# Hand-over from the key/value phase to the attention phase: store waits moved across the boundary, and the first query tile prepared one step earlier

A Trainium2 kernel in raw Bass, reviewed for correctness before it was run.

## The reference

~~~python
import numpy as np
import jax
import jax.numpy as jnp
def _softmax(x, axis=-1):
    return jax.nn.softmax(x, axis=axis)
def _gelu(x):
    return jax.nn.gelu(x, approximate=True)
def _silu(x):
    return jax.nn.silu(x)
def _sigmoid(x):
    return jax.nn.sigmoid(x)
def _layernorm(x, axis=-1, eps=1e-05):
    m = jnp.mean(x, axis=axis, keepdims=True)
    v = jnp.var(x, axis=axis, keepdims=True)
    return (x - m) / jnp.sqrt(v + eps)
def _scatter_add(tgt, idx, src, axis=0):
    return tgt.at[idx].add(src)
def _segment_sum(src, seg, n):
    return jax.ops.segment_sum(src, seg, n)
kernel_name = 'mk_xattn_ffn_d1_seqx_r4_16de3d'
def setup_inputs(seed: int=0):
    np.random.seed(seed)
    _w = jnp.asarray
    def _rec_inputs():
        import jax
        import jax.numpy as jnp
        _rk = jax.random.key(seed)
        x = -0.0002928 + 1 * jax.random.normal(jax.random.fold_in(_rk, 1), (4, 512, 512), jnp.float32)
        _lenS = 512 - jax.random.randint(jax.random.fold_in(_rk, 7), (4,), 0, max(1, 512 // 4) + 1, jnp.int32)
        _lenS2 = 1024 - jax.random.randint(jax.random.fold_in(_rk, 8), (4,), 0, max(1, 1024 // 4) + 1, jnp.int32)
        _ctx_2048P = jax.random.normal(jax.random.fold_in(_rk, 11), (4, 16, 512), jnp.float32)
        _ctx_2048c = jax.random.dirichlet(jax.random.fold_in(_rk, 511), 0.3 * jnp.ones((16,), jnp.float32), (4, 1024))
        _ctx_2048t = jnp.einsum('bsk,bkd->bsd', _ctx_2048c, _ctx_2048P)
        _ctx_2048t = _ctx_2048t * jax.lax.rsqrt(jnp.mean(jnp.square(_ctx_2048t)) + 1e-12) * 0.953939
        ctx_2048 = 4.13588e-05 + 0.999923 * (_ctx_2048t + 0.3 * jax.random.normal(jax.random.fold_in(_rk, 611), (4, 1024, 512), jnp.float32))
        _validS = jnp.arange(512)[None, :] < _lenS[:, None]
        _validS2 = jnp.arange(1024)[None, :] < _lenS2[:, None]
        _causal = jnp.tril(jnp.ones((512, 512), dtype=bool))
        mask_1xSxS2_ff0 = jnp.where(jnp.ones((1, 512, 1024), dtype=bool), 0.0, -1000000000.0).astype(jnp.float32)
        return (x, ctx_2048, mask_1xSxS2_ff0)
    x, ctx_2048, mask_1xSxS2_ff0 = _rec_inputs()
    def _L0_xattn_setup():
        import jax, jax.numpy as jnp
        import numpy as np
        H = 512
        NH = 16
        NKV = 4
        HD = 128
        GROUPS = NH // NKV
        EPS = 1e-06
        B, S, SE = (1, 512, 1024)
        def _rmsnorm(x, w, eps=EPS):
            xf = x.astype(jnp.float32)
            var = jnp.mean(xf * xf, axis=-1, keepdims=True)
            return (xf * jax.lax.rsqrt(var + eps)).astype(x.dtype) * w
        key = jax.random.key(seed)
        ks = jax.random.split(key, 12)
        sc = 0.02
        return {'hidden_states': jax.random.normal(ks[0], (B, S, H), jnp.float32), 'encoder_hidden_states': jax.random.normal(ks[1], (B, SE, H), jnp.float32), 'attention_mask': jnp.zeros((B, S, SE), jnp.float32), 'Wq': jax.random.normal(ks[2], (H, NH * HD), jnp.float32) * sc, 'bq': jax.random.normal(ks[3], (NH * HD,), jnp.float32) * sc, 'Wk': jax.random.normal(ks[4], (H, NKV * HD), jnp.float32) * sc, 'bk': jax.random.normal(ks[5], (NKV * HD,), jnp.float32) * sc, 'Wv': jax.random.normal(ks[6], (H, NKV * HD), jnp.float32) * sc, 'bv': jax.random.normal(ks[7], (NKV * HD,), jnp.float32) * sc, 'Wo': jax.random.normal(ks[8], (NH * HD, H), jnp.float32) * sc, 'qn_w': jnp.ones((HD,), jnp.float32), 'kn_w': jnp.ones((HD,), jnp.float32)}
    _L0_xattn_all = _L0_xattn_setup()
    _L0_xattn_in = {k: v for k, v in _L0_xattn_all.items() if k in ('Wq', 'bq', 'Wk', 'bk', 'Wv', 'bv', 'Wo', 'qn_w', 'kn_w')}
    del _L0_xattn_all
    def _L0_ffn_setup():
        import jax, jax.numpy as jnp
        import numpy as np
        EPS = 1e-05
        RMS_EPS = 1e-06
        def _rmsnorm(x):
            return x * jax.lax.rsqrt(jnp.mean(x * x, axis=-1, keepdims=True) + RMS_EPS)
        def _act_quant(x):
            scale = 127.0 / jnp.clip(jnp.max(jnp.abs(x), axis=-1, keepdims=True), EPS)
            q = jnp.round(jnp.clip(x * scale, -128.0, 127.0)) / scale
            return x + jax.lax.stop_gradient(q - x)
        def _weight_quant(w):
            scale = 1.0 / jnp.clip(jnp.mean(jnp.abs(w)), EPS)
            q = jnp.round(jnp.clip(w * scale, -1.0, 1.0)) / scale
            return w + jax.lax.stop_gradient(q - w)
        def _bitlinear(x, w):
            xq = _act_quant(_rmsnorm(x))
            wq = _weight_quant(w)
            return jnp.einsum('bsi,oi->bso', xq, wq)
        key = jax.random.key(seed)
        k1, k2, k3, k4 = jax.random.split(key, 4)
        B, S, D, F = (2, 512, 512, 2048)
        x = jax.random.normal(k1, (B, S, D), dtype=jnp.float32)
        w_gate = jax.random.normal(k2, (F, D), dtype=jnp.float32) * 0.02
        w_up = jax.random.normal(k3, (F, D), dtype=jnp.float32) * 0.02
        w_down = jax.random.normal(k4, (D, F), dtype=jnp.float32) * 0.02
        return {'x': x, 'w_gate': w_gate, 'w_up': w_up, 'w_down': w_down}
    _L0_ffn_all = _L0_ffn_setup()
    _L0_ffn_in = {k: v for k, v in _L0_ffn_all.items() if k in ('w_gate', 'w_up', 'w_down')}
    del _L0_ffn_all
    return {'x': x, 'ctx_2048': ctx_2048, 'mask_1xSxS2_ff0': mask_1xSxS2_ff0, 'L0_xattn_Wq': _L0_xattn_in['Wq'], 'L0_xattn_bq': _L0_xattn_in['bq'], 'L0_xattn_Wk': _L0_xattn_in['Wk'], 'L0_xattn_bk': _L0_xattn_in['bk'], 'L0_xattn_Wv': _L0_xattn_in['Wv'], 'L0_xattn_bv': _L0_xattn_in['bv'], 'L0_xattn_Wo': _L0_xattn_in['Wo'], 'L0_xattn_qn_w': _L0_xattn_in['qn_w'], 'L0_xattn_kn_w': _L0_xattn_in['kn_w'], 'L0_ffn_w_gate': _L0_ffn_in['w_gate'], 'L0_ffn_w_up': _L0_ffn_in['w_up'], 'L0_ffn_w_down': _L0_ffn_in['w_down']}
def reference(x, ctx_2048, mask_1xSxS2_ff0, L0_xattn_Wq, L0_xattn_bq, L0_xattn_Wk, L0_xattn_bk, L0_xattn_Wv, L0_xattn_bv, L0_xattn_Wo, L0_xattn_qn_w, L0_xattn_kn_w, L0_ffn_w_gate, L0_ffn_w_up, L0_ffn_w_down):
    import jax
    import jax.numpy as jnp
    def _L0_xattn_ref(hidden_states, encoder_hidden_states, attention_mask, Wq, bq, Wk, bk, Wv, bv, Wo, qn_w, kn_w):
        import jax, jax.numpy as jnp
        import numpy as np
        H = 512
        NH = 16
        NKV = 4
        HD = 128
        GROUPS = NH // NKV
        EPS = 1e-06
        B, S, SE = (1, 512, 1024)
        def _rmsnorm(x, w, eps=EPS):
            xf = x.astype(jnp.float32)
            var = jnp.mean(xf * xf, axis=-1, keepdims=True)
            return (xf * jax.lax.rsqrt(var + eps)).astype(x.dtype) * w
        b, s, _ = hidden_states.shape
        se = encoder_hidden_states.shape[1]
        q = (hidden_states @ Wq + bq).reshape(b, s, NH, HD).transpose(0, 2, 1, 3)
        k = (encoder_hidden_states @ Wk + bk).reshape(b, se, NKV, HD).transpose(0, 2, 1, 3)
        v = (encoder_hidden_states @ Wv + bv).reshape(b, se, NKV, HD).transpose(0, 2, 1, 3)
        k = jnp.repeat(k, GROUPS, axis=1)
        v = jnp.repeat(v, GROUPS, axis=1)
        q = _rmsnorm(q, qn_w)
        k = _rmsnorm(k, kn_w)
        scale = 1.0 / np.sqrt(HD).astype(np.float32)
        scores = jnp.einsum('bhsd,bhed->bhse', q, k) * scale
        scores = scores + attention_mask[:, None, :, :]
        probs = jax.nn.softmax(scores.astype(jnp.float32), axis=-1).astype(q.dtype)
        out = jnp.einsum('bhse,bhed->bhsd', probs, v)
        out = out.transpose(0, 2, 1, 3).reshape(b, s, NH * HD)
        return out @ Wo
    def _L0_ffn_ref(x, w_gate, w_up, w_down):
        import jax, jax.numpy as jnp
        import numpy as np
        EPS = 1e-05
        RMS_EPS = 1e-06
        def _rmsnorm(x):
            return x * jax.lax.rsqrt(jnp.mean(x * x, axis=-1, keepdims=True) + RMS_EPS)
        def _act_quant(x):
            scale = 127.0 / jnp.clip(jnp.max(jnp.abs(x), axis=-1, keepdims=True), EPS)
            q = jnp.round(jnp.clip(x * scale, -128.0, 127.0)) / scale
            return x + jax.lax.stop_gradient(q - x)
        def _weight_quant(w):
            scale = 1.0 / jnp.clip(jnp.mean(jnp.abs(w)), EPS)
            q = jnp.round(jnp.clip(w * scale, -1.0, 1.0)) / scale
            return w + jax.lax.stop_gradient(q - w)
        def _bitlinear(x, w):
            xq = _act_quant(_rmsnorm(x))
            wq = _weight_quant(w)
            return jnp.einsum('bsi,oi->bso', xq, wq)
        gate = jax.nn.silu(_bitlinear(x, w_gate))
        up = _bitlinear(x, w_up)
        return _bitlinear(gate * up, w_down)
    x = x + _L0_xattn_ref(_layernorm(x, axis=-1), ctx_2048, mask_1xSxS2_ff0, L0_xattn_Wq, L0_xattn_bq, L0_xattn_Wk, L0_xattn_bk, L0_xattn_Wv, L0_xattn_bv, L0_xattn_Wo, L0_xattn_qn_w, L0_xattn_kn_w)
    x = x + _L0_ffn_ref(_layernorm(x, axis=-1), L0_ffn_w_gate, L0_ffn_w_up, L0_ffn_w_down)
    return x
_drawn_inputs = setup_inputs
def setup_inputs(seed=0):
    import zlib
    import numpy as np
    out = dict(_drawn_inputs(seed))
    spreads = {'L0_xattn_qn_w': (1.0, 0.2), 'L0_xattn_kn_w': (1.0, 0.2)}
    factors = {'L0_xattn_bq': 4.019, 'L0_xattn_bk': 6.485}
    for name, (base, spread) in spreads.items():
        noise = np.random.default_rng([zlib.crc32(name.encode()), seed]).standard_normal(out[name].shape)
        drawn = base * np.exp(spread * noise) if base else spread * noise
        out[name] = jnp.asarray(drawn.astype(out[name].dtype))
    for name, factor in factors.items():
        out[name] = (out[name] * factor).astype(out[name].dtype)
    return out
~~~

## The kernel before

This version passed the check below.

Parts that the change does not touch are left out, as marked.

~~~python
from contextlib import ExitStack
import concourse.bass as bass
from concourse import mybir
F32 = mybir.dt.float32
F32R = mybir.dt.float32r
BF16 = mybir.dt.bfloat16
ALU = mybir.AluOpType
ACT = mybir.ActivationFunctionType
AX_X = mybir.AxisListType.X
P = 128
B, S, D = 4, 512, 512
SE = 1024
NKV, GROUP, HD = 4, 4, 128
F = 2048
DC = D // P
KC = SE // P
FC = F // P
QT = S // P
GW = GROUP * HD
SLICE = 512
LN_EPS, RMS_EPS, QUANT_EPS = 1e-5, 1e-6, 1e-5
ROUND = 12582912.0
HI, LO = 0, 1
PASSES = ((HI, HI), (HI, LO), (LO, HI))
CONSTS = 5
NTILE = B * QT
STAGES = B * NKV
MACROS = STAGES * QT
UNITS = MACROS * GROUP
# ... lines 30 to 38 left out
def constants(nc, ctx, sh, qn_w, kn_w):
    def sb(name, shape, dt):
        return ctx.enter_context(nc.sbuf_tensor(name, shape, dt))
# ... lines 42 to 48 left out
    const_zero = ctx.enter_context(nc.semaphore("const_zero"))
    const_done = sh.const_done = ctx.enter_context(nc.semaphore("const_done"))
    w_loaded = ctx.enter_context(nc.semaphore("headw_loaded"))
# ... lines 52 to 62 left out
            pool.wait_ge(const_zero, 2)
            for t in (sh.ident, sh.ident_bf):
                pool.affine_select(out=t[:, :], in_=t[:, :], compare_op=ALU.not_equal, fill=1.0, base=0,
                                   pattern=[[-1, P]], channel_multiplier=1).then_inc(const_done, 1)
        @block.vector
        def _(dve):
            dve.wait_ge(w_loaded, 32)
            dve.scalar_tensor_tensor(out=sh.gamma[:, :], in0=qkw[:, 0:1], scalar=float(HD) ** -0.5,
                                     in1=qkw[:, 1:2], op0=ALU.mult, op1=ALU.mult).then_inc(const_done, 1)
def attend_state(nc, ctx, sh):
    sh.wq_hl = ctx.enter_context(nc.sbuf_tensor("wq_hl", [P, 2, DC, GW], F32R))
    sh.rowsT = ctx.enter_context(nc.sbuf_tensor("rowsT", [P, 2, DC, S], F32R))
    sh.qT = ctx.enter_context(nc.sbuf_tensor("qT", [P, 2, 2, GROUP, P], F32R))
    for name in ("wq_loaded", "wq_hi", "wq_split", "ln_stats", "ln_mean", "ln_var", "ln_ready", "ln_done",
                 "rows_turned", "rows_hi", "rows_lo", "q_made", "q_biased", "q_squared", "q_mean",
                 "q_ready", "q_normed", "q_turned", "q_hi", "q_lo"):
        sh.sem[name] = ctx.enter_context(nc.semaphore(name))
def phase_kv(nc, sh, context, w_k, b_k, w_v, b_v, w_gate, w_up, w_down, x, w_q, b_q):
    NT = B * KC
    PER = 8
    with ExitStack() as ctx:
        def sb(name, shape, dt):
            return ctx.enter_context(nc.sbuf_tensor(name, shape, dt))
        def psum(name, shape, dt):
            return ctx.enter_context(nc.psum_tensor(name, shape, dt))
        def sem(name):
            return ctx.enter_context(nc.semaphore(name))
        RING = 4
        CH = 4
        CW = D * F // P // CH
        HALF = CW // 2
# ... lines 94 to 105 left out
        v_hl = sb("kv_v_hl", [P, 2, 2, NKV, HD], F32R)
        t_raw = sb("t_raw", [P, CH, CW], F32)
        t_junk = sb("t_junk", [P, CW], BF16)
        t_part = sb("t_part", [P, CH], F32)
        t_rowsum = sb("t_rowsum", [P, 1], F32)
        t_mean = sb("t_mean", [P, 1], F32)
# ... lines 112 to 126 left out
        rowsT_ps = psum("kv_rowsT_ps", [P, DC, P], F32)
        k_ps = [psum(f"kv_k_ps{i}", [P, SLICE], F32) for i in range(2)]
        v_ps = [psum(f"kv_v_ps{i}", [P, SLICE], F32) for i in range(2)]
        kT_ps = psum("kv_kT_ps", [P, NKV, P], F32)
        t_total_ps = psum("t_total_ps", [P, SLICE], F32)
        tern_ps = psum("t_tern_ps", [P, 8, P], BF16)
        w_loaded = [sem(f"kv_w_loaded{i}") for i in range(2)]
        bias_loaded = sem("kv_bias_loaded")
        w_hi, w_lo = sem("kv_w_hi"), sem("kv_w_lo")
        loaded = [sem(f"kv_loaded{i}") for i in range(RING)]
        rows_turned, ctx_hi, ctx_lo = sem("kv_rows_turned"), sem("kv_ctx_hi"), sem("kv_ctx_lo")
        k_made, k_biased, k_squared = sem("kv_k_made"), sem("kv_k_biased"), sem("kv_k_squared")
        k_mean, k_rstd, k_normed = sem("kv_k_mean"), sem("kv_k_rstd"), sem("kv_k_normed")
        k_turned, k_hi, k_lo = sem("kv_k_turned"), sem("kv_k_hi"), sem("kv_k_lo")
        v_made, v_biased, v_hi, v_lo = sem("kv_v_made"), sem("kv_v_biased"), sem("kv_v_hi"), sem("kv_v_lo")
        k_stored = [sem(f"kv_k_stored{i}") for i in range(2)]
        v_stored = [sem(f"kv_v_stored{i}") for i in range(2)]
        t_loaded = [sem(f"t_loaded{c}") for c in range(CH)]
        t_absed, t_rowsummed, t_totalled = sem("t_absed"), sem("t_rowsummed"), sem("t_totalled")
        t_meaned, t_scaled = sem("t_meaned"), sem("t_scaled")
        t_rounded, t_clipped, t_ternary = sem("t_rounded"), sem("t_clipped"), sem("t_ternary")
        t_turned, t_moved = sem("t_turned"), sem("t_moved")
        t_stored = [sem(f"t_stored{i}") for i in range(2)]
        x_loaded, bq_loaded = sem("kv_x_loaded"), sem("kv_bq_loaded")
        S_ = sh.sem
        x_ps = t_total_ps[:, :].rearrange("p (c k) -> p c k", k=P)
        ctx_rows = context.rearrange("b (t p) d -> (b t) p d", p=P)
        ff_chunks = [w_gate.rearrange("(c a p) d -> c p a d", c=CH, p=P),
                     w_up.rearrange("(c a p) d -> c p a d", c=CH, p=P),
                     w_down.rearrange("(c p) (a f) -> c p a f", c=CH, f=D)]
        def drive(engine, step):
            for i in range(PER):
                step(i, i, 0)
            with engine.Fori(1, NT // PER - 1) as g:
                for r in range(PER):
                    step(PER * g + r, r, g)
            for i in range(NT - PER, NT):
                step(i, i % PER, i // PER)
        def chunk_at(r, g, lag):
            c, m = (r - lag) % PER, g + (r - lag) // PER
            if c >= CH or isinstance(m, int) and not 0 <= m < 3:
                return None
            return m, c
        with nc.Block() as block:
            @block.sync
            def _(sp):
# ... lines 173 to 176 left out
                def store(i):
                    sp.wait_ge(k_lo, i + 1)
                    sp.dma_start(sh.keys[i], f32(kT_hl[:, i % 2, :, :, :]).rearrange("p s g k -> p (s g k)")
                                 ).then_inc(k_stored[i % 2], 16)
                    sp.wait_ge(v_lo, i + 1)
                    sp.dma_start(sh.values[i], f32(v_hl[:, i % 2, :, :, :]).rearrange("p s g d -> p (s g d)")
                                 ).then_inc(v_stored[i % 2], 16)
                def load_ff(m, c):
                    if m:
                        sp.wait_ge(t_rounded, CH * (m - 1) + c + 1)
                    sp.dma_start(t_raw[:, c, :].rearrange("p (a d) -> p a d", d=D), ff_chunks[m][c]
                                 ).then_inc(t_loaded[c], 16)
                def store_ff(m, c):
                    n = CH * m + c
                    sp.wait_ge(t_moved, 2 * n + 2)
                    sp.dma_start(sh.ternT[m, :, c, :], ternT[:, n % 2, :]).then_inc(t_stored[n % 2], 16)
                load(0)
                for i, (w, b) in enumerate(((w_k, b_k), (w_v, b_v))):
# ... lines 195 to 198 left out
                    load(i + 1)
                for i in range(NT + 2):
                    if i == 0:
                        for c in range(CH):
                            load_ff(0, c)
                    r, g = i % PER, i // PER
                    if i + 3 < NT:
                        load(i + 3)
                    if (at := chunk_at(r, g, 7)) and at[0] < 2:
                        load_ff(at[0] + 1, at[1])
                    if i >= 2:
                        store(i - 2)
                    if at := chunk_at(r, g, 9):
                        store_ff(*at)
                    if i == 23:
                        sp.wait_ge(t_rounded, 2 * CH + 1)
                        sp.dma_start(x_rows, x[0].rearrange("(t p) d -> p t d", p=P)).then_inc(x_loaded, 16)
                    if i == 25:
                        sp.wait_ge(t_rounded, 3 * CH)
                        sp.dma_start(wq_raw, w_q.rearrange("(c p) (g n) -> g p c n", p=P, g=NKV)[0]
                                     ).then_inc(S_["wq_loaded"], 16)
                        sp.dma_start(bq, b_q[0:GW].rearrange("(a n) -> a n", a=1).broadcast_to([P, GW])
                                     ).then_inc(bq_loaded, 16)
                for p in range(2):
                    sp.wait_ge(k_stored[p], 16 * (NT // 2))
                    sp.wait_ge(v_stored[p], 16 * (NT // 2))
                    sp.wait_ge(t_stored[p], 16 * (3 * CH // 2))
            @block.tensor
            def _(pe):
                def turn_rows(i, slot, j, first=False):
                    pe.wait_ge(loaded[slot], 16 * j + 16)
                    if not first:
                        pe.wait_ge(ctx_lo, i)
                    for c in range(DC):
                        mm = pe.transpose(rowsT_ps[:, c, :], rows[:, slot, c * P:(c + 1) * P], sh.ident[:, :])
                    mm.then_inc(rows_turned, 1)
                def project(i, p, which, out_ps, free, made):
                    if not (isinstance(i, int) and i < 2):
                        pe.wait_ge(free, i - 1)
                    n = 0
                    for c in range(DC):
                        for a, b in PASSES:
# ... lines 241 to 251 left out
                def turn_ff(m, c, half):
                    n = CH * m + c
                    if half == 0:
                        pe.wait_ge(t_ternary, n + 1)
# ... lines 256 to 278 left out
                def turn_first_queries():
                    pe.wait_ge(S_["q_normed"], 1)
                    for h in range(GROUP):
                        mm = pe.transpose(x_ps[:, h, :], q_sb[:, h, :], sh.ident[:, :])
                    mm.then_inc(S_["q_turned"], 1)
                def step(i, r, g):
                    last = isinstance(i, int) and i == NT - 1
                    end = isinstance(i, int) and i >= NT - PER
                    p, turn = r % 2, chunk_at(r, g, 7)
                    if isinstance(i, int) and i == 0:
                        turn_rows(0, 0, 0, first=True)
                        pe.wait_ge(w_lo, DC)
                    if not last:
                        turn_rows(i + 1, (r + 1) % RING, 2 * g + (r + 1) // RING)
                    pe.wait_ge(ctx_lo, i + 1)
# ... lines 294 to 296 left out
                        pe.matmul(t_total_ps[:, 0:1], sh.ones[:, :], t_rowsum[:, :], start=True,
                                  stop=True).then_inc(t_totalled, 1)
                    if isinstance(i, int) and i == 0:
                        pe.wait_ge(w_lo, 2 * DC)
                    else:
                        turn_keys(i - 1, 1 - p)
                    if turn:
                        turn_ff(*turn, 0)
                    if last:
                        turn_first_queries()
                    project(i, p, 1, v_ps, v_biased, v_made)
                    if turn:
                        turn_ff(*turn, 1)
                    if end and 1 <= r <= QT:
                        turn_x(r - 1)
                    if end and r == 6:
                        first_queries()
                    if last:
                        turn_keys(i, p)
                drive(pe, step)
            @block.scalar
            def _(act):
                def split_hi(w):
                    act.wait_ge(w_loaded[w], 16)
                    for c in range(DC):
                        act.activation(w_hl[:, w, HI, c, :], w_raw[:, w, c * SLICE:(c + 1) * SLICE], ACT.Copy
                                       ).then_inc(w_hi, 1)
                def context_hi(i, p):
                    act.wait_ge(rows_turned, i + 1)
                    if not (isinstance(i, int) and i < 2):
                        act.wait_ge(v_made, i - 1)
                    act.activation(ctxT[:, p, HI, :, :], rowsT_ps[:, :, :], ACT.Copy).then_inc(ctx_hi, 1)
                def value_hi(i, p, j):
                    act.wait_ge(v_biased, i + 1)
                    if not (isinstance(i, int) and i < 2):
                        act.wait_ge(v_stored[p], 16 * j)
                    act.activation(v_hl[:, p, HI, :, :], v_sb[:, p, :].rearrange("p (g d) -> p g d", d=HD),
                                   ACT.Copy).then_inc(v_hi, 1)
                def key_hi(i, p, j):
                    act.wait_ge(k_turned, i + 1)
                    if not (isinstance(i, int) and i < 2):
                        act.wait_ge(k_stored[p], 16 * j)
                    act.activation(kT_hl[:, p, HI, :, :], kT_ps[:, :, :], ACT.Copy).then_inc(k_hi, 1)
                def squares(i, p):
# ... lines 341 to 352 left out
                def move_ff(m, c, half):
                    n = CH * m + c
                    act.wait_ge(t_turned, 2 * n + half + 1)
                    if half == 0 and not (isinstance(n, int) and n < 2):
                        act.wait_ge(t_stored[c % 2], 8 * (n - c % 2))
                    act.activation(ternT[:, c % 2, half * HALF:(half + 1) * HALF],
                                   tern_ps[:, :, :].rearrange("p a k -> p (a k)"), ACT.Copy).then_inc(t_moved, 1)
                def x_hi(j):
                    act.wait_ge(S_["rows_turned"], j + 1)
                    act.activation(sh.rowsT[:, HI, :, j * P:(j + 1) * P], x_ps, ACT.Copy
                                   ).then_inc(S_["rows_hi"], 1)
                def wq_hi(chunks):
                    act.wait_ge(S_["wq_loaded"], 16)
                    for c in chunks:
                        act.activation(sh.wq_hl[:, HI, c, :], wq_raw[:, c, :], ACT.Copy
                                       ).then_inc(S_["wq_hi"], 1)
                def query_squares():
                    act.wait_ge(S_["q_biased"], 1)
                    for h in range(GROUP):
                        q = act.activation(q_junk[:, h, :], q_sb[:, h, :], ACT.Square,
                                           accum_out=q_ssq[:, h:h + 1])
                    q.then_inc(S_["q_squared"], 1)
                def query_hi():
                    act.wait_ge(S_["q_turned"], 1)
                    act.activation(sh.qT[:, 0, HI, :, :], x_ps, ACT.Copy, scale=sh.gamma[:, 0:1]
                                   ).then_inc(S_["q_hi"], 1)
                def step(i, r, g):
                    end = isinstance(i, int) and i >= NT - PER
                    p, j = r % 2, PER // 2 * g + (r - 1) // 2
                    turn, more = chunk_at(r, g, 7), chunk_at(r, g, 0)
                    if isinstance(i, int) and i == 0:
                        split_hi(0)
                        context_hi(0, 0)
                        split_hi(1)
                    if not (isinstance(i, int) and i == NT - 1):
                        context_hi(i + 1, 1 - p)
                    if not (isinstance(i, int) and i == 0):
                        value_hi(i - 1, 1 - p, j)
                        key_hi(i - 1, 1 - p, j)
                    if isinstance(i, int) and i == NT - 1:
                        query_squares()
                    squares(i, p)
                    if turn:
                        move_ff(*turn, 0)
                        move_ff(*turn, 1)
                    if more:
                        sum_ff(*more)
                    if end and 1 <= r <= QT:
                        x_hi(r - 1)
                    if end and r in (4, 5):
                        wq_hi(range(2 * r - 8, 2 * r - 6))
                    if isinstance(i, int) and i == NT - 1:
                        query_hi()
                        value_hi(i, p, NT // 2 - 1)
                        key_hi(i, p, NT // 2 - 1)
                drive(act, step)
            @block.vector
            def _(dve):
                def split_lo(w):
                    for c in range(DC):
                        dve.wait_ge(w_hi, w * DC + c + 1)
                        dve.tensor_tensor(w_hl[:, w, LO, c, :], w_raw[:, w, c * SLICE:(c + 1) * SLICE],
                                          f32(w_hl[:, w, HI, c, :]), ALU.subtract).then_inc(w_lo, 1)
                def context_lo(i, p):
                    dve.wait_ge(ctx_hi, i + 1)
                    dve.tensor_tensor(ctxT[:, p, LO, :, :], rowsT_ps[:, :, :], f32(ctxT[:, p, HI, :, :]),
# ... lines 419 to 444 left out
                def row_sum_ff(m):
                    dve.wait_ge(t_absed, CH * (m + 1))
                    dve.reduce_sum(t_rowsum[:, :], t_part[:, :], AX_X).then_inc(t_rowsummed, 1)
                def mean_ff(m):
# ... lines 449 to 454 left out
                def clip_ff(m, c):
                    dve.wait_ge(t_rounded, CH * m + c + 1)
                    dve.tensor_scalar(w_raw[:, c % 2, :], w_raw[:, c % 2, :], ROUND + 1.0, ROUND - 1.0,
                                      ALU.min, ALU.max).then_inc(t_clipped, 1)
# ... lines 459 to 463 left out
                def x_normalise(j):
                    dve.wait_ge(S_["ln_ready"], j + 1)
                    dve.wait_ge(t_rounded, 3 * CH)
                    if j >= 2:
                        dve.wait_ge(S_["rows_turned"], j - 1)
                    dve.tensor_scalar(x_norm[:, j % 2, :], x_rows[:, j, :], x_mean_var[:, j, 0:1],
                                      x_rstd[:, j:j + 1], ALU.subtract, ALU.mult).then_inc(S_["ln_done"], 1)
                def x_lo(j):
                    dve.wait_ge(S_["rows_hi"], j + 1)
                    dst = sh.rowsT[:, :, :, j * P:(j + 1) * P]
                    dve.tensor_tensor(dst[:, LO], x_ps, f32(dst[:, HI]), ALU.subtract).then_inc(S_["rows_lo"], 1)
                def wq_lo(chunks):
                    for c in chunks:
                        dve.wait_ge(S_["wq_hi"], c + 1)
                        dve.tensor_tensor(sh.wq_hl[:, LO, c, :], wq_raw[:, c, :], f32(sh.wq_hl[:, HI, c, :]),
                                          ALU.subtract).then_inc(S_["wq_split"], 1)
# ... lines 480 to 484 left out
                def query_norm():
                    dve.wait_ge(S_["q_ready"], 1)
                    dve.tensor_tensor(q_sb, q_sb, q_rstd[:, :].unsqueeze(2).broadcast_to([P, GROUP, HD]),
                                      ALU.mult).then_inc(S_["q_normed"], 1)
                def query_lo():
                    dve.wait_ge(S_["q_hi"], 1)
                    dve.scalar_tensor_tensor(out=sh.qT[:, 0, LO, :, :], in0=x_ps, scalar=sh.gamma[:, 0:1],
                                             in1=f32(sh.qT[:, 0, HI, :, :]), op0=ALU.mult, op1=ALU.subtract
                                             ).then_inc(S_["q_lo"], 1)
                def step(i, r, g):
                    p = r % 2
                    end = isinstance(i, int) and i >= NT - PER
                    first, last = isinstance(i, int) and i == 0, isinstance(i, int) and i == NT - 1
                    clip, mean = chunk_at(r, g, 6), chunk_at(r, g, 4) and r == 4
                    if first:
                        split_lo(0)
                        context_lo(0, 0)
                        split_lo(1)
                        dve.wait_ge(bias_loaded, 32)
                    else:
                        value_bias(i - 1, 1 - p)
                    if not last:
                        context_lo(i + 1, 1 - p)
                    if not first:
                        value_lo(i - 1, 1 - p)
                    if mean:
                        row_sum_ff(g)
                    if end and 2 <= r <= QT + 1:
                        x_lo(r - 2)
                    if end and 1 <= r <= QT:
                        x_normalise(r - 1)
                    if last:
                        query_bias()
                    key_bias(i, p)
                    if not first:
                        key_lo(i - 1, 1 - p)
                    if mean:
                        mean_ff(g)
                    if clip:
                        clip_ff(*clip)
                    if end and r in (5, 6):
                        wq_lo(range(2 * r - 10, 2 * r - 8))
                    if last:
                        query_norm()
                    key_norm(i, p)
                    if end and r < QT:
                        x_statistics(r)
                    if last:
                        query_lo()
                        value_bias(i, p)
                        value_lo(i, p)
                        key_lo(i, p)
                drive(dve, step)
            @block.gpsimd
            def _(pool):
                def key_rstd(i, p):
                    squared = held(pool, i + 1)
                    pool.wait_ge(sh.const_done, CONSTS)
# ... lines 543 to 548 left out
                def round_ff(m, c):
                    n = CH * m + c
                    scaled, over = held(pool, m + 1), held(pool, n - 1)
                    pool.wait_ge(w_lo, 2 * DC)
                    if c == 0:
                        pool.wait_ge(t_scaled, scaled)
                    if not (isinstance(n, int) and n < 2):
                        pool.wait_ge(t_ternary, over)
                    pool.tensor_scalar(w_raw[:, c % 2, :], t_raw[:, c, :], t_scale[:, :], ROUND, ALU.mult,
                                       ALU.add).then_inc(t_rounded, 1)
                def unround_ff(m, c):
                    n = CH * m + c
                    clipped, over = held(pool, n + 1), held(pool, 2 * n - 2)
                    pool.wait_ge(sh.const_done, CONSTS)
                    pool.wait_ge(t_clipped, clipped)
                    if not (isinstance(n, int) and n < 2):
                        pool.wait_ge(t_turned, over)
                    pool.tensor_scalar(tern[:, c % 2, :], w_raw[:, c % 2, :], -ROUND, 1.0, ALU.add, ALU.mult
                                       ).then_inc(t_ternary, 1)
                def step(i, r, g):
                    if isinstance(i, int) and i == NT - 1:
                        pool.wait_ge(S_["q_squared"], 1)
                        pool.tensor_scalar(q_msq[:, :], q_ssq[:, :], 1.0 / HD, RMS_EPS, ALU.mult, ALU.add
                                           ).then_inc(S_["q_mean"], 1)
                        pool.wait_ge(S_["q_mean"], 1)
                        pool.tensor_tensor(q_rstd[:, :], q_msq[:, :], sh.minus_half[:, :], ALU.pow
                                           ).then_inc(S_["q_ready"], 1)
                    key_rstd(i, r % 2)
                    if at := chunk_at(r, g, 6):
                        unround_ff(*at)
                    if at := chunk_at(r, g, 5):
                        round_ff(*at)
                    if isinstance(i, int) and i >= NT - PER and r < QT:
                        pool.wait_ge(S_["ln_mean"], r + 1)
                        pool.tensor_scalar(x_var_eps[:, r:r + 1], x_mean_var[:, r, 1:2], 1.0, LN_EPS,
                                           ALU.mult, ALU.add).then_inc(S_["ln_var"], 1)
# ... lines 585 to 588 left out
def phase_attend(nc, sh, x, mask, w_q, b_q, w_o):
    with ExitStack() as ctx:
        def sb(name, shape, dt):
            return ctx.enter_context(nc.sbuf_tensor(name, shape, dt))
        def psum(name, shape, dt):
            return ctx.enter_context(nc.psum_tensor(name, shape, dt))
        def sem(name):
            return ctx.enter_context(nc.semaphore(name))
        RING = 4
# ... lines 598 to 600 left out
        bq = sb("bq", [P, NKV, GW], F32)
        mask_sb = sb("mask_sb", [P, QT, SE], F32)
        keysT = sb("keysT", [P, 2 * 2 * SE], F32R)
        vals = sb("vals", [P, 2, KC, HD], F32R)
        rows = sb("rows", [P, 2, D], F32)
        rows_n = sb("rows_n", [P, 2, D], F32)
# ... lines 607 to 672 left out
        with nc.Block() as block:
            @block.sync
            def _(sp):
# ... lines 676 to 681 left out
                def load_keys(s, b, g, slot):
                    for part in range(2):
                        sp.dma_start(
                            f32(keysT[:, bass.ds((slot * 2 + part) * SE, SE)]).rearrange("p (t k) -> p t k", k=P),
                            keys_by_tile[bass.ds(g, 1), :, part, bass.ds(b * KC, KC), :]
                            .rearrange("a p t k -> p (a t) k")).then_inc(keys_loaded, 16)
                def load_vals(s, b, g):
                    for part in range(2):
                        sp.dma_start(f32(vals[:, part, :, :]),
                                     vals_by_tile[bass.ds(g, 1), :, part, bass.ds(b * KC, KC), :]
                                     .rearrange("a p t d -> p (a t) d")).then_inc(vals_loaded, 16)
                def load_rows(n, j):
# ... lines 694 to 697 left out
                                 ).then_inc(acc_loaded[j], 16)
                def store_acc(b, j):
                    sp.wait_ge(o_added, QT * (NKV * b + NKV - 1) + j + 1)
                    sp.dma_start(sh.x1[bass.ds(QT * b + j, 1)].rearrange("a p d -> p (a d)"), acc[:, j, :]
                                 ).then_inc(acc_stored[j], 16)
                def next_stage(s, b1, g1, slot1):
                    through = held(sp, QT * GROUP * s)
                    sp.wait_ge(wq_split, DC * (s + 1))
                    load_wq(s + 1, g1)
                    sp.wait_ge(keys_loaded, 32 * (s + 1))
                    sp.wait_ge(scored, through)
                    load_keys(s + 1, b1, g1, slot1)
                    sp.wait_ge(wo_split, GROUP * (s + 1))
                    load_wo(s + 1, g1)
                load_keys(0, 0, 0, 0)
                sp.dma_start(bq[:, :, :], b_q.rearrange("(a n) -> a n", a=1).broadcast_to([P, NKV * GW])
                             .rearrange("p (g n) -> p g n", g=NKV)).then_inc(bq_loaded, 16)
                for j in range(QT):
                    sp.dma_start(mask_sb[:, j, :], mask_rows[j]).then_inc(mask_loaded[j], 16)
                load_wo(0, 0)
                load_vals(0, 0, 0)
                for j in range(QT):
                    load_acc(j, j)
                def body(b, g, ln=False):
                    s = NKV * b + g
                    b1, g1 = (b + 1, 0) if ln else (b, g + 1)
                    slot1 = 0 if ln else (g + 1) % 2
                    if ln:
                        sp.wait_ge(ln_done, QT * (b + 1))
                        for j in range(2):
                            load_rows(QT * (b + 1) + j, j)
                    next_stage(s, b1, g1, slot1)
                    if ln:
# ... lines 731 to 755 left out
            def _(pe):
# ... lines 757 to 771 left out
                def turn_queries(m):
                    pe.wait_ge(q_normed, m + 1)
                    for h in range(GROUP):
                        mm = pe.transpose(head_ps[:, h * P:(h + 1) * P], q_sb[:, h, :], sh.ident[:, :])
                    mm.then_inc(q_turned, 1)
                def scores(k, m, s, slot, qslot, h, key_slot):
                    if not (isinstance(k, int) and k < 2):
# ... lines 779 to 814 left out
                def macro(m, s, g, qt, b, first=False, final=False, ln=None):
# ... lines 816 to 819 left out
                    for h in range(GROUP):
                        if h == 0:
                            pe.wait_ge(q_lo, m + 1)
                            if qt == 0:
                                pe.wait_ge(keys_loaded, 32 * (s + 1))
# ... lines 825 to 867 left out
            def _(act):
# ... lines 869 to 876 left out
                def query_hi(m, slot):
                    act.wait_ge(q_turned, m + 1)
                    if not (isinstance(m, int) and m < 2):
                        act.wait_ge(scored, GROUP * (m - 1))
                    act.activation(qT[:, slot, HI, :, :], head_ps[:, :].rearrange("p (h k) -> p h k", k=P),
                                   ACT.Copy, scale=sh.gamma[:, 0:1]).then_inc(q_hi, 1)
                def exp(k, ring):
                    act.wait_ge(masked, k + 1)
# ... lines 885 to 931 left out
            def _(dve):
# ... lines 933 to 949 left out
                def query_bias(m, g):
                    dve.wait_ge(q_made, m + 1)
                    if not (isinstance(m, int) and m == 0):
                        dve.wait_ge(q_turned, m)
                    dve.tensor_tensor(q_sb[:, :, :].rearrange("p h d -> p (h d)"), row_ps[:, :],
                                      bq[:, bass.ds(g, 1), :].rearrange("p a n -> p (a n)"), ALU.add
                                      ).then_inc(q_biased, 1)
                def query_norm(m):
                    dve.wait_ge(q_ready, m + 1)
                    dve.tensor_tensor(q_sb[:, :, :], q_sb[:, :, :],
                                      q_rstd[:, :].unsqueeze(2).broadcast_to([P, GROUP, HD]), ALU.mult
                                      ).then_inc(q_normed, 1)
                def query_lo(m, slot):
                    dve.wait_ge(q_hi, m + 1)
                    dve.scalar_tensor_tensor(out=qT[:, slot, LO, :, :].rearrange("p h k -> p (h k)"),
                                             in0=head_ps[:, :], scalar=sh.gamma[:, 0:1],
                                             in1=f32(qT[:, slot, HI, :, :]).rearrange("p h k -> p (h k)"),
                                             op0=ALU.mult, op1=ALU.subtract).then_inc(q_lo, 1)
                def add_mask(k, ring, qt, slot):
                    made, turned = held(dve, k + 1), held(dve, 2 * (k - RING) + 2)
                    dve.wait_ge(mask_loaded[qt], 16)
                    dve.wait_ge(scored, made)
                    if not (isinstance(k, int) and k < RING):
# ... lines 973 to 1037 left out
            def _(pool):
# ... lines 1039 to 1047 left out
                def query_rstd(m):
# ... lines 1049 to 1053 left out
                    pool.wait_ge(q_mean, m + 1)
                    pool.tensor_tensor(q_rstd[:, :], msq[:, :], sh.minus_half[:, :], ALU.pow).then_inc(q_ready, 1)
                def normalise(k, ring):
                    value = held(pool, k + 1)
# ... lines 1058 to 1061 left out
                def split_wq(s, c, last_use):
# ... lines 1063 to 1068 left out
                    pool.tensor_scalar(wq_hl[:, HI, c, :], wq_raw[:, c, :], 1.0, 1.0, ALU.mult, ALU.mult
                                       ).then_inc(wq_hi, 1)
                    pool.wait_ge(wq_hi, DC * s + c + 1)
                    pool.tensor_tensor(wq_hl[:, LO, c, :], wq_raw[:, c, :], f32(wq_hl[:, HI, c, :]),
                                       ALU.subtract).then_inc(wq_split, 1)
# ... lines 1074 to 1101 left out
def phase_ffn(nc, sh, out):
    with ExitStack() as ctx:
        def sb(name, shape, dt):
            return ctx.enter_context(nc.sbuf_tensor(name, shape, dt))
        def psum(name, shape, dt):
            return ctx.enter_context(nc.psum_tensor(name, shape, dt))
        def sem(name):
            return ctx.enter_context(nc.semaphore(name))
        RING = 4
        FS = F // SLICE
# ... lines 1112 to 1134 left out
        HINV, HFACT, DD = range(3)
# ... lines 1136 to 1460 left out
def build(nc, x, ctx_2048, mask, w_q, b_q, w_k, b_k, w_v, b_v, w_o, qn_w, kn_w, w_gate, w_up, w_down, out):
    sh = Shared()
    sh.keys = nc.dram_tensor("keys_scratch", (B * KC, P, 2 * NKV * P), F32, kind="Internal").ap()
    sh.values = nc.dram_tensor("values_scratch", (B * KC, P, 2 * NKV * HD), F32, kind="Internal").ap()
    sh.ternT = nc.dram_tensor("ternary_scratch", (3, P, 4, D * F // P // 4), BF16, kind="Internal").ap()
    sh.x1 = nc.dram_tensor("x1_scratch", (NTILE, P, D), F32, kind="Internal").ap()
# ... lines 1467 to 1473 left out
_INS = ["x", "ctx_2048", "mask_1xSxS2_ff0", "L0_xattn_Wq", "L0_xattn_bq", "L0_xattn_Wk", "L0_xattn_bk",
        "L0_xattn_Wv", "L0_xattn_bv", "L0_xattn_Wo", "L0_xattn_qn_w", "L0_xattn_kn_w", "L0_ffn_w_gate",
        "L0_ffn_w_up", "L0_ffn_w_down"]
_OUTS = [((4, 512, 512), "float32")]
def kernel(**inputs):
# ... lines 1479 to 1484 left out
    for name in _INS:
        a = _np.ascontiguousarray(inputs[name])
        arrays[f"in_{name}_dram"] = a
        args.append(nc.dram_tensor(f"in_{name}_dram", a.shape, _mybir.dt.from_np(a.dtype), kind="ExternalInput").ap())
    for i, (shape, dtype) in enumerate(_OUTS):
        dt = _mybir.dt.from_np(_np.dtype(dtype))
        args.append(nc.dram_tensor(f"out_{i}_dram", shape, dt, kind="ExternalOutput").ap())
# ... lines 1492 to 1496 left out
~~~

## The change

The change shortens the seam between `phase_kv` and `phase_attend`. The waits for the last key, value and ternary stores move out of the end of the first phase to a point behind the first key load of the second. Their semaphores move into `attend_state` so that they outlive the first phase. The query tile of stage 0 is also projected, biased, squared and normalised one pipeline step earlier, with the Wq split moved ahead to match, so that less serial work is left in the last step.

~~~diff
--- before.py
+++ after.py
@@ -74,9 +74,10 @@
     sh.rowsT = ctx.enter_context(nc.sbuf_tensor("rowsT", [P, 2, DC, S], F32R))
     sh.qT = ctx.enter_context(nc.sbuf_tensor("qT", [P, 2, 2, GROUP, P], F32R))
     for name in ("wq_loaded", "wq_hi", "wq_split", "ln_stats", "ln_mean", "ln_var", "ln_ready", "ln_done",
                  "rows_turned", "rows_hi", "rows_lo", "q_made", "q_biased", "q_squared", "q_mean",
-                 "q_ready", "q_normed", "q_turned", "q_hi", "q_lo"):
+                 "q_ready", "q_normed", "q_turned", "q_hi", "q_lo", "kv_k_stored0", "kv_k_stored1",
+                 "kv_v_stored0", "kv_v_stored1", "t_stored0", "t_stored1"):
         sh.sem[name] = ctx.enter_context(nc.semaphore(name))
 def phase_kv(nc, sh, context, w_k, b_k, w_v, b_v, w_gate, w_up, w_down, x, w_q, b_q):
     NT = B * KC
     PER = 8
@@ -138,16 +139,16 @@
         k_made, k_biased, k_squared = sem("kv_k_made"), sem("kv_k_biased"), sem("kv_k_squared")
         k_mean, k_rstd, k_normed = sem("kv_k_mean"), sem("kv_k_rstd"), sem("kv_k_normed")
         k_turned, k_hi, k_lo = sem("kv_k_turned"), sem("kv_k_hi"), sem("kv_k_lo")
         v_made, v_biased, v_hi, v_lo = sem("kv_v_made"), sem("kv_v_biased"), sem("kv_v_hi"), sem("kv_v_lo")
-        k_stored = [sem(f"kv_k_stored{i}") for i in range(2)]
-        v_stored = [sem(f"kv_v_stored{i}") for i in range(2)]
+        k_stored = [sh.sem[f"kv_k_stored{i}"] for i in range(2)]
+        v_stored = [sh.sem[f"kv_v_stored{i}"] for i in range(2)]
         t_loaded = [sem(f"t_loaded{c}") for c in range(CH)]
         t_absed, t_rowsummed, t_totalled = sem("t_absed"), sem("t_rowsummed"), sem("t_totalled")
         t_meaned, t_scaled = sem("t_meaned"), sem("t_scaled")
         t_rounded, t_clipped, t_ternary = sem("t_rounded"), sem("t_clipped"), sem("t_ternary")
         t_turned, t_moved = sem("t_turned"), sem("t_moved")
-        t_stored = [sem(f"t_stored{i}") for i in range(2)]
+        t_stored = [sh.sem[f"t_stored{i}"] for i in range(2)]
         x_loaded, bq_loaded = sem("kv_x_loaded"), sem("kv_bq_loaded")
         S_ = sh.sem
         x_ps = t_total_ps[:, :].rearrange("p (c k) -> p c k", k=P)
         ctx_rows = context.rearrange("b (t p) d -> (b t) p d", p=P)
@@ -218,12 +219,8 @@
                         sp.dma_start(wq_raw, w_q.rearrange("(c p) (g n) -> g p c n", p=P, g=NKV)[0]
                                      ).then_inc(S_["wq_loaded"], 16)
                         sp.dma_start(bq, b_q[0:GW].rearrange("(a n) -> a n", a=1).broadcast_to([P, GW])
                                      ).then_inc(bq_loaded, 16)
-                for p in range(2):
-                    sp.wait_ge(k_stored[p], 16 * (NT // 2))
-                    sp.wait_ge(v_stored[p], 16 * (NT // 2))
-                    sp.wait_ge(t_stored[p], 16 * (3 * CH // 2))
             @block.tensor
             def _(pe):
                 def turn_rows(i, slot, j, first=False):
                     pe.wait_ge(loaded[slot], 16 * j + 16)
@@ -308,9 +305,9 @@
                     if turn:
                         turn_ff(*turn, 1)
                     if end and 1 <= r <= QT:
                         turn_x(r - 1)
-                    if end and r == 6:
+                    if end and r == 5:
                         first_queries()
                     if last:
                         turn_keys(i, p)
                 drive(pe, step)
@@ -385,23 +382,23 @@
                         context_hi(0, 0)
                         split_hi(1)
                     if not (isinstance(i, int) and i == NT - 1):
                         context_hi(i + 1, 1 - p)
+                    if end and r == 6:
+                        query_squares()
                     if not (isinstance(i, int) and i == 0):
                         value_hi(i - 1, 1 - p, j)
                         key_hi(i - 1, 1 - p, j)
-                    if isinstance(i, int) and i == NT - 1:
-                        query_squares()
                     squares(i, p)
                     if turn:
                         move_ff(*turn, 0)
                         move_ff(*turn, 1)
                     if more:
                         sum_ff(*more)
                     if end and 1 <= r <= QT:
                         x_hi(r - 1)
-                    if end and r in (4, 5):
-                        wq_hi(range(2 * r - 8, 2 * r - 6))
+                    if end and r in (3, 4):
+                        wq_hi(range(2 * r - 6, 2 * r - 4))
                     if isinstance(i, int) and i == NT - 1:
                         query_hi()
                         value_hi(i, p, NT // 2 - 1)
                         key_hi(i, p, NT // 2 - 1)
@@ -512,20 +509,20 @@
                     if end and 2 <= r <= QT + 1:
                         x_lo(r - 2)
                     if end and 1 <= r <= QT:
                         x_normalise(r - 1)
-                    if last:
+                    if end and r == 6:
                         query_bias()
                     key_bias(i, p)
                     if not first:
                         key_lo(i - 1, 1 - p)
                     if mean:
                         mean_ff(g)
                     if clip:
                         clip_ff(*clip)
-                    if end and r in (5, 6):
-                        wq_lo(range(2 * r - 10, 2 * r - 8))
-                    if last:
+                    if end and r in (4, 5):
+                        wq_lo(range(2 * r - 8, 2 * r - 6))
+                    if end and r == 6:
                         query_norm()
                     key_norm(i, p)
                     if end and r < QT:
                         x_statistics(r)
@@ -565,9 +562,9 @@
                         pool.wait_ge(t_turned, over)
                     pool.tensor_scalar(tern[:, c % 2, :], w_raw[:, c % 2, :], -ROUND, 1.0, ALU.add, ALU.mult
                                        ).then_inc(t_ternary, 1)
                 def step(i, r, g):
-                    if isinstance(i, int) and i == NT - 1:
+                    if isinstance(i, int) and i == NT - 2:
                         pool.wait_ge(S_["q_squared"], 1)
                         pool.tensor_scalar(q_msq[:, :], q_ssq[:, :], 1.0 / HD, RMS_EPS, ALU.mult, ALU.add
                                            ).then_inc(S_["q_mean"], 1)
                         pool.wait_ge(S_["q_mean"], 1)
@@ -709,11 +706,16 @@
                     load_keys(s + 1, b1, g1, slot1)
                     sp.wait_ge(wo_split, GROUP * (s + 1))
                     load_wo(s + 1, g1)
                 load_keys(0, 0, 0, 0)
+                for p in range(2):
+                    sp.wait_ge(sh.sem[f"kv_k_stored{p}"], 16 * (B * KC // 2))
+                    sp.wait_ge(sh.sem[f"kv_v_stored{p}"], 16 * (B * KC // 2))
+                    sp.wait_ge(sh.sem[f"t_stored{p}"], 16 * (3 * 4 // 2))
+                sp.dma_start(mask_sb[:, 0, :], mask_rows[0]).then_inc(mask_loaded[0], 16)
                 sp.dma_start(bq[:, :, :], b_q.rearrange("(a n) -> a n", a=1).broadcast_to([P, NKV * GW])
                              .rearrange("p (g n) -> p g n", g=NKV)).then_inc(bq_loaded, 16)
-                for j in range(QT):
+                for j in range(1, QT):
                     sp.dma_start(mask_sb[:, j, :], mask_rows[j]).then_inc(mask_loaded[j], 16)
                 load_wo(0, 0)
                 load_vals(0, 0, 0)
                 for j in range(QT):
~~~

## The check

The check is the build for the chip, then a run in the instruction-level simulator with its race detector on. The run must end, and the outputs must be finite and agree with the reference within bounds. The ways it can end:

A. it passes
B. a data race: two accesses to the same memory (SBUF, PSUM or DRAM) that nothing orders, a PSUM bank conflict among them
C. a semaphore race: a wait that different increments can meet, or an increment or clear that is not ordered with a wait and can change what the wait sees
D. deadlock or hang: instructions wait on each other for ever, whether the build finds the cycle, the simulator stops, or the run times out
E. NaN or inf turns up in an output or on the way
F. wrong values: finite, but they differ from the reference by more than the check allows
G. a read of memory that was never written or still holds another tile's data, or an access out of bounds
H. the build refuses the kernel: no space, an operand or instruction that the hardware rules do not allow, or a check of the builder such as low-precision accumulation
I. the chip stops the program with an error

## The review, before the run

**Store waits moved to `phase_attend`.** The counts agree. NT = 4·8 = 32, so each parity of `k_stored` and `v_stored` reaches 16·16 = 256, which is `16 * (B * KC // 2)`. There are 12 ternary chunks, so each `t_stored` reaches 96. Each of these semaphores has one store in flight at a time, because `key_hi`, `value_hi` and `move_ff` wait for the previous store of that parity.

**`load_keys(0, 0, 0, 0)` ahead of the waits, DRAM side.** It reads tiles 0 to 7 of `sh.keys`. `key_hi(30)` and `key_hi(31)` wait for `k_stored` at 240, and SP then waits for `k_lo`, so stores 0 to 29 are ordered before it.

**The same load, SBUF side.** The question is whether slot 0 of `keysT` overlays `kT_hl`, `v_hl` or `ternT`, which the last stores may still be reading. The sizes visible suggest that it falls over `rows` and `ctxT` of the earlier phase. The allocations are partly hidden, so some race risk remains. The first SBUF writes visible on the other engines depend on mask, bias, weight or value loads that SP issues after the waits.

**Wq split one step earlier.** `wq_hi` runs at r = 3, 4 and waits for `wq_loaded`, issued by SP at i = 25. `wq_lo` runs at r = 4, 5 and waits for `wq_hi` chunk by chunk. This is safe.

**`first_queries` at r = 5.** It needs the whole Wq split, which DVE finishes in step 29 after `x_lo(3)`. That also covers reuse of `x_ps`, provided the hidden body waits for `wq_split` at DC. What DVE needs in step 29 comes from PE work earlier than `first_queries`, so there is no cycle here.

**Query chain in step i = 30 (r = 6).** This place deserves the least trust. Each engine runs its own stream in order, so call order within the step matters.

ACT in step 30:
- `context_hi(31)`
- `query_squares()`, which starts with `act.wait_ge(S_["q_biased"], 1)`
- `value_hi(29)`, which raises `v_hi` from 29 to 30
- `key_hi(29)`, then `squares(30)`

DVE in step 30:
- `value_bias(29)`
- `context_lo(31)`
- `value_lo(29)`, which subtracts the HI half that `value_hi(29)` writes and so needs `v_hi` at 30
- `query_bias()`, the producer of `q_biased`

ACT cannot reach `value_hi(29)` until `q_biased` is 1. DVE cannot reach `query_bias()` until `v_hi` is 30. After ACT's step 29 the count is only 29, because step i handles value tile i − 1. No other visible code raises either semaphore in this phase. The body of `value_lo` is hidden, but it cannot form the LO half without the HI half of the same tile.

The old order had no such cycle. `query_squares` stood after `value_hi(i - 1)` and `key_hi(i - 1)`, so `value_lo` could finish and DVE could go on to `query_bias`. Moving the call to r = 6 also lifted it above `value_hi`, while `query_bias` stayed below `value_lo`.

The other engines then stop too:
- Pool waits for `q_squared` at the head of step 30, before `key_rstd(30)`.
- PE stops in step 31 at `turn_keys(30)` for want of a normalised key tile.
- SP stops at `store(29)`, since `key_lo(29)` comes after `query_bias` on DVE.

The condition is reached unconditionally: `drive` unrolls i = 24 to 31, and i = 30 gives r = 6 with `end` true. No timing avoids it. The hang comes before any of the relocated store waits.

**Numerics and shapes.** The arithmetic, operands and dtypes are unchanged. Six semaphores stay allocated through `phase_attend`, which should fit.

Chances: A 3%, B 3%, C 1%, D 91%, E 0.5%, F 0.5%, G 0.5%, H 0.5%, I 0%.

Forecast: D

## The result

The version deadlocked.

~~~text
DeadlockException: Deadlock detected!
simulate(): machine quiescent with 16 timeline(s) still parked — deadlock:
  core 0 I-1510: parked on SemWait { wait: SyncWait { sync_type: semaphore, id: 146, ant_name: Some("kv_k_normed"), wait_mode: sem_ge_imm, wait_value: Some(31), wait_reg: None }, receive_overhead_ns: 12 }
  core 0 I-2021: parked on DeviceAcquire { device: Engine { engine: Activation, component: WAIT_STAGE }, role: OTHER, parts: DeviceParts { mask: 65535, mode: 0 } }
  core 0 I-2021: parked on SemWait { wait: SyncWait { sync_type: semaphore, id: 115, ant_name: Some("q_biased"), wait_mode: sem_ge_imm, wait_value: Some(1), wait_reg: None }, receive_overhead_ns: 8 }
  core 0 I-2022: parked on DeviceAcquire { device: Engine { engine: Activation, component: WAIT_STAGE }, role: OTHER, parts: DeviceParts { mask: 65535, mode: 0 } }
  core 0 I-2023: parked on DeviceAcquire { device: Engine { engine: Activation, component: WAIT_STAGE }, role: OTHER, parts: DeviceParts { mask: 65535, mode: 0 } }
  core 0 I-2024: parked on DeviceAcquire { device: Engine { engine: Activation, component: WAIT_STAGE }, role: OTHER, parts: DeviceParts { mask: 65535, mode: 0 } }
  core 0 I-2026: parked on DeviceAcquire { device: Engine { engine: Activation, component: WAIT_STAGE }, role: OTHER, parts: DeviceParts { mask: 65535, mode: 0 } }
  core 0 I-2506: parked on SemWait { wait: SyncWait { sync_type: semaphore, id: 152, ant_name: Some("kv_v_hi"), wait_mode: sem_ge_imm, wait_value: Some(30), wait_reg: None }, receive_overhead_ns: 7 }
  core 0 I-2508: parked on DeviceAcquire { device: Engine { engine: DVE, component: WAIT_STAGE }, role: OTHER, parts: DeviceParts { mask: 65535, mode: 0 } }
  core 0 I-2784: parked on SemWait { wait: SyncWait { sync_type: semaphore, id: 116, ant_name: Some("q_squared"), wait_mode: sem_ge_imm, wait_value: Some(1), wait_reg: None }, receive_overhead_ns: 35 }
  core 0 I-2786: parked on DeviceAcquire { device: Engine { engine: Pool, component: WAIT_STAGE }, role: OTHER, parts: DeviceParts { mask: 65535, mode: 0 } }
  core 0 I-2788: parked on DeviceAcquire { device: Engine { engine: Pool, component: WAIT_STAGE }, role: OTHER, parts: DeviceParts { mask: 65535, mode: 0 } }
  core 0 I-318: parked on SemWait { wait: SyncWait { sync_type: semaphore, id: 149, ant_name: Some("kv_k_lo"), wait_mode: sem_ge_imm, wait_value: Some(30), wait_reg: None }, receive_overhead_ns: 0 }
  Core 0: ACT waits for DVE, DVE waits for ACT.
  The program has branches, so an instruction said to be still to come may never run.
[cut]
~~~

## The repair

A later version passed the same check. Against the failing version:

~~~diff
--- before.py
+++ after.py
@@ -377,22 +377,22 @@
                     end = isinstance(i, int) and i >= NT - PER
                     p, j = r % 2, PER // 2 * g + (r - 1) // 2
                     turn, more = chunk_at(r, g, 7), chunk_at(r, g, 0)
                     if isinstance(i, int) and i == 0:
                         split_hi(0)
                         context_hi(0, 0)
                         split_hi(1)
                     if not (isinstance(i, int) and i == NT - 1):
                         context_hi(i + 1, 1 - p)
-                    if end and r == 6:
-                        query_squares()
                     if not (isinstance(i, int) and i == 0):
                         value_hi(i - 1, 1 - p, j)
+                        if end and r == 6:
+                            query_squares()
                         key_hi(i - 1, 1 - p, j)
                     squares(i, p)
                     if turn:
                         move_ff(*turn, 0)
                         move_ff(*turn, 1)
                     if more:
                         sum_ff(*more)
                     if end and 1 <= r <= QT:
                         x_hi(r - 1)
~~~

## Why

**The fault.** The change did two things to `query_squares()` on ACT. It moved the call from the last step to r = 6, and it lifted the call from below `key_hi(i - 1, 1 - p, j)` to above `value_hi(i - 1, 1 - p, j)`. On DVE `query_bias()` moved to the same step but stayed below `value_lo(i - 1, 1 - p)`. The second move closes a cycle.

**Code order.** With NT = 32 and PER = 8, `drive` unrolls i = 24 to 31. In these steps `end` is true, and r = 6 means i = 30.

- ACT, step 30: `context_hi(31)`, `query_squares()`, `value_hi(29)`, `key_hi(29)`, `squares(30)`.
- DVE, step 30: `value_bias(29)`, `context_lo(31)`, `value_lo(29)`, `query_bias()`, `key_bias(30)`, `key_lo(29)`, `query_norm()`, `key_norm(30)`.

**Who waits for whom.** `query_squares` opens with `act.wait_ge(S_["q_biased"], 1)`. Its producer, `query_bias()`, stands behind `value_lo(29)` on DVE.

`value_lo(29)` waits for `kv_v_hi` at 29 + 1 = 30. The call that raises it to 30 is `value_hi(29)`, which stands behind `query_squares()` on ACT. The last such call before it, in ACT's step 29, was `value_hi(28)`, so the count is 29 and stays there.

**The tool's lines.** The report parks one instruction on `q_biased` at 1 and one on `kv_v_hi` at 30, and concludes "ACT waits for DVE, DVE waits for ACT". The other semaphore waits shown follow from the cycle:

- `q_squared` at 1: Pool's wait at the head of step i = NT - 2 = 30. Its producer is the stalled `query_squares`.
- `kv_k_lo` at 30: SP's `store(29)`. `key_lo(29)` is behind `query_bias` on DVE.
- `kv_k_normed` at 31: by the count 30 + 1, PE's `turn_keys(30)` in step 31. `key_norm(30)` is behind `query_norm` on DVE.

One `WAIT_STAGE` entry carries the id I-2021 of the stalled `q_biased` wait itself; the others have ids just after the stalled ones on ACT, DVE and Pool, which fits instructions queued behind them.

**The repair.** It moves `query_squares()` to between `value_hi(29)` and `key_hi(29)`. `value_hi(29)` then raises `v_hi` to 30 without needing `q_biased`, `value_lo(29)` finishes, and DVE reaches `query_bias()`.

No new cycle appears. `key_hi(29)` still stands behind `query_squares`, but the `key_lo(29)` that needs it comes after `query_bias` on DVE. Pool gets `q_squared` and raises `q_ready`, and `query_norm` follows. This is a cure: an edge of the cycle is gone and no wait was dropped or weakened.

**Lines with no part in it.** The repair leaves untouched the relocated store waits, the six semaphores in `attend_state`, the mask load order, the earlier Wq split, `first_queries` at r = 5 and Pool's NT - 2. All of them stand in the version that passed.

**Not settled.** The body of `value_lo` is left out above; its wait is inferred from the parked DVE wait at 30. Two other placements should also break the cycle, both not run: `query_squares()` after `key_hi`, as in the old order, or `query_bias()` above `value_lo` on DVE. Nothing shown measures whether the reordering saves time.

## On a chip

It would hang on a chip as well. Each wait can be met only by an instruction queued behind the other wait, the PSUM page of the Trainium skill describes the ScalarE and VectorE queues as strict FIFO, and its page "Debugging Trainium Hangs" lists an unsatisfiable set of semaphore waits as a cause of kernel hangs. No chip run is shown.

## The review in hindsight

The review was right, in both the letter and the cause. The deciding step was writing out step 30 of ACT and DVE in call order and then counting: "ACT cannot reach `value_hi(29)` until `q_biased` is 1. DVE cannot reach `query_bias()` until `v_hi` is 30." Those are the two waits at the centre of the tool's report.

It also named beforehand where Pool, PE and SP would stop: `q_squared`, `turn_keys(30)` and `store(29)`. The report's waits on `q_squared` at 1, `kv_k_normed` at 31 and `kv_k_lo` at 30 match.

One link was inferred, and the review said so: "The body of `value_lo` is hidden, but it cannot form the LO half without the HI half of the same tile." The parked wait on `kv_v_hi` at 30 bears it out.

The doubt it kept about a race between the early `load_keys` and the last stores found no support. The later version kept those lines and passed with the race detector on.

## What to carry to other kernels

When a call that waits on another engine is moved, list the affected step of both engines in call order. For each wait, check that nothing the producer's engine must pass first depends on work queued behind the waiter. Moving a call to another trip and moving it within the trip are separate changes: here the place within the trip, above `value_hi`, closed the cycle, and the repair kept the earlier trip. Where a hand-off gets stuck, first let the waiting engine do the work that the producer still needs.
